# A change to a kernel

A Trainium2 kernel in Tile for eight cores. Each change is traced through the code before it is run; then its result is given, and at the end why.

## The inputs

From the reference program:

~~~python
kernel_name = 'mk_cond_resid_d2_seqx_r4_6558fc'
~~~

The reference program's inputs, by name, type and shape, before any split over the cores:

~~~text
x: bfloat16 [2, 1024, 256]
cond_256: bfloat16 [2, 64]
L0_cond_q_right: bfloat16 [4, 64]
L0_cond_spectral_gate: bfloat16 [1, 1, 1, 64]
L1_cond_Wq: bfloat16 [256, 256]
L1_cond_Wk: bfloat16 [256, 256]
L1_cond_Wv: bfloat16 [256, 256]
L1_cond_Wo: bfloat16 [256, 256]
L1_cond_g1w: bfloat16 [256, 64]
L1_cond_g1b: bfloat16 [256]
L1_cond_b1w: bfloat16 [256, 64]
L1_cond_b1b: bfloat16 [256]
L1_cond_g2w: bfloat16 [256, 64]
L1_cond_g2b: bfloat16 [256]
L1_cond_b2w: bfloat16 [256, 64]
L1_cond_b2b: bfloat16 [256]
L1_cond_gate_w: bfloat16 [1024, 256]
L1_cond_hid_w: bfloat16 [1024, 256]
L1_cond_out_w: bfloat16 [256, 1024]
~~~

## The kernel

This version passes the check below. Lines that stand in the diff are not repeated here, as marked.

~~~python
import ml_dtypes
import numpy as np
from contextlib import ExitStack
import concourse.bass as bass
from concourse import mybir
from concourse.libnrt import PhysicalAddress
from concourse.replica_groups import get_dma_mask_from_physical, logical_to_physical_core_id
BF = mybir.dt.bfloat16
F32 = mybir.dt.float32
I32 = mybir.dt.int32
ACT = mybir.ActivationFunctionType
OP = mybir.AluOpType
AX = mybir.AxisListType
ET = mybir.EngineType
D_LO, D_HI = 1e-20, 1e30
def input_shard_spec():
    own = ("core_b", "hbm")
    return {
        "x": ("core_a", own, None),
        "L1_cond_gate_w": (own, None),
        "L1_cond_hid_w": (own, None),
        "L1_cond_out_w": (None, own),
    }
C_ID, C_DG, C_EYE, C_MSK, C_SEL = 0, 128, 192, 200, 208
N_SEL = 32
C_END = C_SEL + 2 * N_SEL
def _const_table():
    ls = np.array([[0, -1, -1, -1], [1, 0, -1, 1], [1, 1, 0, -1], [1, -1, 1, 0]], np.float32)
    rx = np.zeros((4, 4, 4), np.float32)
    rx[0] = np.eye(4)
    rx[1] = [[0, -1, 0, 0], [1, 0, 0, 0], [0, 0, 0, 1], [0, 0, -1, 0]]
    rx[2] = [[0, 0, -1, 0], [0, 0, 0, -1], [1, 0, 0, 0], [0, 1, 0, 0]]
    rx[3] = [[0, 0, 0, -1], [0, 0, 1, 0], [0, -1, 0, 0], [1, 0, 0, 0]]
    rx[1:] *= -1.0
    tab = np.zeros((128, C_END), np.float32)
    tab[:, C_ID:C_ID + 128] = np.eye(128)
    eye = np.eye(4)
    for p in range(128):
        jj = p // 64
        tab[p, C_DG + p % 64] = 1.0
        for i in range(4):
            for jt in range(2):
                tab[p, C_EYE + i * 2 + jt] = eye[i, 2 * jt + jj]
        tab[p, C_MSK + p // 16] = 0.25
    for jj in range(2):
        s = tab[:, C_SEL + jj * N_SEL:]
        s[0, 0:16] = eye.reshape(16)
        s[1, 0:16] = ls.reshape(16)
        for i in range(4):
            for jt in range(2):
                s[2 + i, 16 + jt * 4:20 + jt * 4] = rx[i].T[2 * jt + jj]
        s[0, 24] = s[1, 25] = 1.0
        for i in range(4):
            s[2 + i, 28 + i] = 1.0
    return tab
def kernel(tc, ins, outs):
    nc = tc.nc
    x = ins["x"].rearrange("b t d -> (b t) d")
    out = outs[0].rearrange("b t d -> (b t) d")
    W = lambda n: ins["L1_cond_" + n]
    table = nc.inline_tensor(_const_table().astype(ml_dtypes.bfloat16), name="const_table")
    pe, a, v, g, sp = nc.tensor, nc.scalar, nc.vector, nc.gpsimd, nc.sync
    with ExitStack() as es:
        cp = es.enter_context(tc.tile_pool(name="cp", bufs=1))
        wk = es.enter_context(tc.tile_pool(name="wk", bufs=2))
        pp = es.enter_context(tc.tile_pool(name="pp", bufs=7))
        ps = es.enter_context(tc.tile_pool(name="ps", bufs=1, space=bass.MemoryType.PSUM))
        ct = lambda shape, dt, name: cp.tile(shape, dt, name=name)
        wt_ = lambda shape, dt, name: wk.tile(shape, dt, tag=name, name=name)
        ntile = [0]
        def bank(b, nb=1):
            ntile[0] += 1
# ... lines 73 to 86 stand in the diff
        gt = ct([1, 64], BF, "gt")
        tab = ct([128, C_END], BF, "tab")
        xs = ct([128, 2, 256], BF, "xs")
        gw = ct([128, 4, 2, 64], BF, "gw")
        gb = ct([128, 4, 2], BF, "gb")
        tb = ct([128, 64], BF, "tb")
        wn = {n: ct([128, 2, 256], BF, n) for n in ["Wq", "Wk", "Wv", "Wo", "gate_w", "hid_w", "out_w"]}
        qp = lambda n: W(n).rearrange("(q p) d -> p q d", p=128)
        qb = lambda n: W(n).rearrange("(q p) -> p q", p=128)
        sp.dma_start(out=tab[:], in_=table[:, :])
        a.dma_start(out=qn[0:2], in_=ins["cond_256"][:, :])
        sp.dma_start(out=qn[2:6], in_=ins["L0_cond_q_right"][:, :])
        a.dma_start(out=gt[:], in_=ins["L0_cond_spectral_gate"].rearrange("a b c d -> (a b c) d"))
        a.dma_start(out=wn["Wv"][:], in_=qp("Wv"))
        a.preload_act_table_set("natural_log_exp_and_others")
        sp.dma_start(out=xs[:], in_=x.rearrange("(q p) d -> p q d", p=128))
        for i, n in enumerate(["g1", "b1"]):
            g.dma_start(out=gw[:, i], in_=qp(n + "w"))
        for i, n in enumerate(["g1", "b1"]):
            g.dma_start(out=gb[:, i], in_=qb(n + "b"))
        bat = sp.snap(sp.partition_id() // 4)
        sp.dma_start(out=tb[:], in_=ins["cond_256"][bass.ds(bat, 1), :].partition_broadcast(128))
        sp.dma_start(out=wn["Wq"][:], in_=qp("Wq"))
        sp.dma_start(out=wn["Wk"][:], in_=qp("Wk"))
        for n in ["gate_w", "hid_w", "out_w", "Wo"]:
            sp.dma_start(out=wn[n][:], in_=qp(n))
        for i, n in ((2, "g2"), (3, "b2")):
            sp.dma_start(out=gw[:, i], in_=qp(n + "w"))
            sp.dma_start(out=gb[:, i], in_=qb(n + "b"))
        ident = tab[:, C_ID:C_ID + 128]
        jk = ct([128, 512], BF, "jk")
        VA = ct([128, 544], BF, "VA")
        VAv = VA[:].rearrange("p (k h d) -> p k h d", k=2, h=16)
        v.memset(jk[:], 0.0)
        jones = ct([128, 128], BF, "jones")
        v.memset(jones[:], 1.0)
        mean = ct([128, 128], BF, "mean")
        v.memset(mean[:], 1.0 / 256)
        mhalf = ct([128, 1], F32, "mhalf")
        v.memset(mhalf[:], -0.5)
        v.memset(VAv[:, :, :, 16:17], 1.0)
        epsn = ct([128, 1], F32, "epsn")
        epsq = ct([128, 1], F32, "epsq")
        v.memset(epsn[:], 1e-6)
        v.memset(epsq[:], 1e-8)
        def warm(k, tile, n=512):
            for _ in range(k):
                pe.matmul(tile[:, 0:n], jk[:, 0:128], jk[:, 0:n], start=True, stop=True)
        oJ = bank(7)
        warm(5, oJ)
        mf = ct([128, 8], F32, "mf")
        g.tensor_copy(mf[:], tab[:, C_MSK:C_MSK + 8])
        tq = bank(0)
        for jj in range(2):
            r = slice(64 * jj, 64 * jj + 64)
            pe.matmul(tq[r, 0:N_SEL], qn[:], tab[0:6, C_SEL + jj * N_SEL:C_SEL + (jj + 1) * N_SEL],
                      start=True, stop=True)
        tg = bank(1)
        for jj in range(2):
            r = slice(64 * jj, 64 * jj + 64)
            pe.matmul(tg[r, 0:1], gt[:], jones[0:1, 0:1], start=True, stop=True)
        qs = ct([128, N_SEL], F32, "qs")
        v.tensor_copy(qs[:], tq[:, 0:N_SEL])
        sq = ct([128, 2, 4], F32, "sq")
        q8 = qs[:, 24:32].rearrange("p (a b) -> p a b", a=2)
        v.tensor_mul(sq[:], q8, q8)
        nn = ct([128, 2], F32, "nn")
        lnn = ct([128, 2], F32, "lnn")
        lns = ct([128, 1], F32, "lns")
        rs = ct([128, 1], F32, "rs")
        prod = ct([128, 4, 2, 4], F32, "prod")
        Lb = qs[:, 0:16].rearrange("p (i o k) -> p i o k", i=4, o=1).broadcast_to([128, 4, 2, 4])
        Rb = qs[:, 16:24].rearrange("p (o j k) -> p o j k", o=1, j=2).broadcast_to([128, 4, 2, 4])
        M8 = ct([128, 8], F32, "M8")
        v.tensor_reduce(nn[:], sq[:], AX.X, OP.add)
        a.activation(lnn[:], nn[:], ACT.Ln, bias=epsq[:], accum_out=lns[:])
        a.activation(rs[:], lns[:], ACT.Exp, scale=-0.5)
        v.tensor_tensor(prod[:], Lb, Rb, OP.mult)
        v.tensor_reduce(M8[:].rearrange("p (i j) -> p i j", i=4), prod[:], AX.X, OP.add)
        v.tensor_scalar(M8[:], M8[:], tg[:, 0:1], None, OP.mult)
        M = ct([128, 4, 2], BF, "M")
        v.scalar_tensor_tensor(M[:].rearrange("p i j -> p (i j)"), M8[:], rs[:], tab[:, C_EYE:C_EYE + 8],
                               OP.mult, OP.add)
        A = ct([128, 2, 256], BF, "A")
        A2 = ct([128, 2, 256], BF, "A2")
        dg = tab[:, C_DG:C_DG + 64].rearrange("p (o c) -> p o c", o=1).broadcast_to([128, 4, 64])
        for jt in range(2):
            v.tensor_tensor(A[:, jt].rearrange("p (i c) -> p i c", i=4), dg,
                            M[:, :, jt:jt + 1].broadcast_to([128, 4, 64]), OP.mult)
        gains, gprods, bbs = [], [], []
        def gain_products(s):
            gp = ct([128, 4, 64], F32, f"gprod{s}")
            g.tensor_tensor(gp[:], gw[:, 2 * s:2 * s + 2].rearrange("p a q d -> p (a q) d"),
                            tb[:].rearrange("p (o d) -> p o d", o=1).broadcast_to([128, 4, 64]), OP.mult)
            gprods.append(gp)
        def gain_sums(s):
            gs = ct([128, 4], F32, f"gs{s}")
            v.tensor_reduce(gs[:], gprods[s][:], AX.X, OP.add)
            v.tensor_tensor(gs[:], gs[:], gb[:, 2 * s:2 * s + 2].rearrange("p a q -> p (a q)"), OP.add)
            gains.append(gs)
        gain_products(0)
        def transpose4(src, t16):
            for i in range(2):
                for q in range(2):
                    pe.transpose(t16[:, i * 256 + q * 128:i * 256 + q * 128 + 128],
                                 src[:, q, i * 128:(i + 1) * 128], ident)
        flat = lambda t: t.rearrange("p a b -> p (a b)")
        xT = ct([128, 2, 256], BF, "xT")
        wt = {n: ct([128, 2, 256], BF, n + "T") for n in ["Wq", "Wk", "Wv", "Wo"]}
        FW = ct([128, 3, 512], BF, "FW")
        warm(1, oJ)
        t = bank(2)[:].bitcast(BF)
        transpose4(xs, t)
        warm(3, oJ, 256)
        a.copy(flat(xT[:]), t[:, 0:512])
        tq16 = bank(3)[:].bitcast(BF)
        tk16 = bank(2)[:].bitcast(BF)
        KT = ct([128, 2, 256], BF, "KT")
        Qs = ct([128, 2, 2, 128], BF, "Qs")
        QP = ct([128, 2, 2, 8, 128], BF, "QP")
        xn = ct([128, 2, 256], BF, "xn")
        tsl = [slice(q * 128, (q + 1) * 128) for q in range(2)]
        x1T = [bank(4 + q)[:, 0:256] for q in range(2)]
        tv16 = bank(6)[:].bitcast(BF)
        def mean_square(dst, sqs):
            for i in range(2):
                pe.matmul(dst, mean[:], sqs[:, i * 128:(i + 1) * 128], start=i == 0, stop=i == 1)
        def ln_exp(src, eps, name):
            ln = wt_([128, 128], F32, "ln")
            inv = wt_([128, 128], F32, name)
            a.activation(ln[:], src, ACT.Ln, bias=eps)
            a.activation(inv[:], ln[:], ACT.Exp, scale=-0.5)
            return inv
        for q in range(2):
            for c in range(2):
                for i in range(2):
                    pe.matmul(x1T[q][:, c * 128:(c + 1) * 128], A[:, i, c * 128:(c + 1) * 128], xT[:, i, tsl[q]],
                              start=i == 0, stop=i == 1)
        sqs = [wt_([128, 256], BF, "sqs") for q in range(2)]
        for q in range(2):
            a.activation(sqs[q][:], x1T[q], ACT.Square)
        transpose4(wn["Wq"], tq16)
        ms = [bank(0)[:, 0:128], bank(1)[:, 0:128]]
        mean_square(ms[0], sqs[0])
        transpose4(wn["Wk"], tk16)
        mean_square(ms[1], sqs[1])
        gain_sums(0)
        v.tensor_copy(flat(wt["Wq"][:]), tq16[:, 0:512])
        bbb = ct([128, 2, 128], BF, "bbb")
        for i in range(2):
            g.tensor_scalar(bbb[:, i], jones[:], gains[0][:, 2 + i:3 + i], None, OP.mult)
        v.tensor_copy(flat(wt["Wk"][:]), tk16[:, 0:512])
        t7 = bank(7)
        inv1 = [ln_exp(ms[q], epsn[:], "inv") for q in range(2)]
        transpose4(wn["Wv"], tv16)
        warm(3, t7, 256)
        a.copy(flat(wt["Wv"][:]), tv16[:, 0:512])
        def own_xn(q, chunks=(0, 1)):
            for i in chunks:
                v.scalar_tensor_tensor(xn[:, i, tsl[q]], x1T[q][:, i * 128:(i + 1) * 128], gains[0][:, i:i + 1],
                                       inv1[q][:], OP.mult, OP.mult)
        pr = {}
        def bias_proj(nm, c, dst):
            for i in range(2):
                pe.matmul(dst, wt[nm][:, i, c * 128:(c + 1) * 128], bbb[:, i], start=i == 0, stop=False)
        def own_proj(q, nm, c, dst):
            for i in range(2):
                pe.matmul(dst, wt[nm][:, i, c * 128:(c + 1) * 128], xn[:, i, tsl[q]], start=False, stop=i == 1)
        def q_masks(lt, c, hs, eng):
            for h in hs:
                if eng is a:
                    a.activation(QP[:, lt, c, h], Qs[:, lt, c], ACT.Copy, scale=mf[:, h:h + 1])
                else:
                    eng.tensor_scalar(QP[:, lt, c, h], Qs[:, lt, c], tab[:, C_MSK + h:C_MSK + h + 1], None, OP.mult)
        def own_v(q, t):
            for i in range(2):
                pe.matmul(t[:, 0:256], bbb[:, i], wt["Wv"][:, i], start=i == 0, stop=False)
            for i in range(2):
                pe.matmul(t[:, 0:256], xn[:, i, tsl[q]], wt["Wv"][:, i], start=False, stop=i == 1)
        def own_v_out(vb):
            v.tensor_copy(VAv[:, :, :, 0:16], vb[:].rearrange("p (k h d) -> p k h d", k=2, h=16))
        def keys(slot, c, kt):
            if slot == 0:
                return KT[:, c, kt * 128:(kt + 1) * 128]
            return KR[:, slot - 1, c * 256 + kt * 128:c * 256 + kt * 128 + 128]
        def vals(slot, kt, h):
            if slot == 0:
                return VAv[:, kt, h, :]
            return VR[:, slot - 1, kt * 272 + h * 17:kt * 272 + h * 17 + 17]
# ... lines 276 to 315 stand in the diff
            transpose4(wn[nm], t16)
        def weight_out(nm):
            dst = flat(wt["Wo"][:]) if nm == "Wo" else FW[:, ("gate_w", "hid_w", "out_w").index(nm)]
            v.tensor_copy(dst, twt[nm][:, 0:512])
        def arms(engines):
            for arm in tc.SwitchCoreId(engines, n=512):
                r = arm.logical % 8
                yield arm, r, lambda d: logical_to_physical_core_id(
                    (arm.logical - r + d) % 128, arm.node_id_4, trn_type="TRN2")
        def send_to_batch(pairs, sem):
            for arm, r, phys in arms([ET.Pool]):
                for s in range(1, 4):
                    dst = phys(r // 4 * 4 + (r + s) % 4)
                    pa = PhysicalAddress.from_phys(dst, node_id=arm.node_id_4)
                    mask = get_dma_mask_from_physical(arm.pa.phys, dst)
                    for src, land_ in pairs:
                        cc.remote_dma(land_[:, 3 - s], src, remote_sem=sem, pid=pa.pnc, routing_id=pa.rid,
                                      dma_engine_mask=mask)
        OT = ct([128, 2, 256], BF, "OT")
# ... lines 335 to 453 stand in the diff
        def part(nm, i):
            for q in range(2):
                pe.transpose(twt[nm][:, i * 256 + q * 128:i * 256 + q * 128 + 128],
                             wn[nm][:, q, i * 128:(i + 1) * 128], ident)
# ... lines 458 to 474 stand in the diff
        bias_proj("Wq", 1, qc1)
        own_xn(0)
        own_proj(0, "Wk", 0, kc0)
        own_proj(0, "Wq", 0, qc0)
        own_proj(0, "Wq", 1, qc1)
        own_xn(1, (0,))
        a.copy(KT[:, 0, tsl[0]], kc0)
        v.tensor_copy(Qs[:, 0, 0], qc0)
        kc1 = bank(4)
        bias_proj("Wk", 1, kc1[:, tsl[0]])
        own_proj(0, "Wk", 1, kc1[:, tsl[0]])
        q_masks(0, 0, range(3), v)
        q_masks(0, 0, (3, 4, 5), a)
        own_xn(1, (1,))
        kr = bank(6)
        bias_proj("Wk", 0, kr[:, 0:128])
        vb = bank(2)
        for i in range(2):
            pe.matmul(vb[:, 0:256], bbb[:, i], wt["Wv"][:, i], start=i == 0, stop=False)
        scores(0)
        own_proj(1, "Wk", 0, kr[:, 0:128])
        q_masks(0, 0, (6, 7), v)
        v.tensor_copy(KT[:, 0, tsl[1]], kr[:, 0:128])
        v.tensor_copy(Qs[:, 0, 1], qc1)
        bias_proj("Wk", 1, kc1[:, tsl[1]])
        own_proj(1, "Wk", 1, kc1[:, tsl[1]])
        scores(1)
        q_masks(0, 1, range(4), v)
        q_masks(0, 1, (5, 6, 7), g)
        v.tensor_copy(KT[:, 1], kc1[:, 0:256])
        for i in range(2):
            pe.matmul(vb[:, 0:256], xn[:, i, tsl[0]], wt["Wv"][:, i], start=False, stop=i == 1)
        t7 = t7[:].bitcast(BF)
        for i in range(n):
            probs(i)
            if i + 2 < n:
                scores(i + 2)
            if i == 0:
                own_v(1, vb[:, 256:512])
                q_masks(0, 1, (4,), v)
                own_v_out(vb)
            if i == 1:
                qr = bank(5)
                for c in range(2):
                    bias_proj("Wq", c, qr[:, c * 128:(c + 1) * 128])
                    own_proj(1, "Wq", c, qr[:, c * 128:(c + 1) * 128])
                v.tensor_copy(Qs[:, 1], qr[:, 0:256].rearrange("p (c l) -> p c l", c=2))
                q_masks(1, 0, range(8), v)
                q_masks(1, 1, range(4), v)
            if i == 2:
# ... lines 525 to 531 stand in the diff
                send_to_batch(((KT[:].rearrange("p c m -> p (c m)"), KR), (VA[:], VR)), kvsem)
                q_masks(1, 1, range(4, 8), g)
                cc.wait_inc(kvsem, 6 * 16, acquire=[KR[:], VR[:]])
                gain_products(1)
                g.tensor_scalar(A2[:], A[:], 2.0, None, OP.mult)
            if i == 8:
# ... lines 538 to 602 stand in the diff
            for lt in range(2):
                O[lt] = bank(6 + lt)
                for h in range(16):
                    c, hh = h // 8, h % 8
                    S = bank(3 * (h % 2), 2)
                    for s in range(4):
                        mv = KT[:, c, :] if s == 0 else KR[:, s - 1, c * 256:c * 256 + 256]
                        pe.matmul(S[:, s * 256:(s + 1) * 256], QP[:, lt, c, hh], mv, start=True, stop=True)
                    mx = wt_([128, 1], F32, "mx")
                    v.tensor_reduce(mx[:], S[:], AX.X, OP.max)
                    v.tensor_scalar(mx[:], mx[:], -1.0, None, OP.mult)
                    P = pp.tile([128, 1536], BF, tag="P", name="P")
                    a.activation(P[:, 0:1024], S[:], ACT.Exp, bias=mx[:])
                    t16 = bank(2 + 3 * (h % 2))[:].bitcast(BF)
                    for k in range(8):
                        pe.transpose(t16[:, k * 128:(k + 1) * 128], P[:, k * 128:(k + 1) * 128], ident)
                    PT = pp.tile([128, 1536], BF, tag="P", name="PT")
                    v.tensor_copy(PT[:, 0:1024], t16)
# ... lines 621 to 627 stand in the diff
                T.h1()
                T.square_act()
# ... lines 630 to 660 stand in the diff
~~~

## The check

Each version is built for the chip and then run in the instruction-level simulator with its race detector on. The run must end, and the outputs must be finite and agree with the reference within bounds. A version can fail by a data race, a semaphore race, a deadlock, NaN or inf, wrong values, a read of memory that it has not written, or a refusal by the build. The simulator fills memory that was never written with NaN and refuses most reads of bytes that still belong to an earlier tile. Tile gives a tile its slot at its first write; tiles of one tag take their slots in the order in which the code first writes them, while other ready work may be reordered; a deadlock over slots is found when the kernel is built. The race detector takes semaphore waits and drains, with what follows from them, as order. Queue order serves between TensorE's matmuls and transposes, except in the row-tile case below; on another engine it does not order a compute instruction's write after an earlier compute instruction's read, whatever the distance. It also counts as data races, when nothing orders them, two engines on one PSUM bank and 32-partition quadrant, reads included; two matmuls from different row tiles of one tiling mode into one bank and quadrant; and two Pool instructions in which different Q7 cores both read or both write the same 16 partitions, the cores being counted from each operand's start partition. A wait on an engine's compute instruction covers its earlier compute instructions. Most reads of SBUF or PSUM bytes last written under another tensor's name are refused, padding included.

## Change 1, to the kernel above

~~~diff
--- before.py
+++ after.py
@@ -73,14 +73,14 @@
             return ps.tile([128, 512 * nb], F32, name=f"ps{ntile[0]}", offset=b * 2048)
         landA = ct([128, 8, 256], BF, "landA")
         landB = ct([128, 8, 258], BF, "landB")
-        landR = ct([128, 8, 256], BF, "landR")
+        landR = ct([128, 8, 512], BF, "landR")
         v.memset(landB[:, :, 256:257], 1.0)
         KR = ct([128, 3, 512], BF, "KR")
         VR = ct([128, 3, 544], BF, "VR")
         FR = ct([128, 3, 1536], BF, "FR")
         cc = es.enter_context(tc.collective(replica_groups=[list(range(8))],
-                                            shared_outs=[landA[:], landB[:], landR[:], KR[:], VR[:], FR[:]], sems=5))
-        kvsem, fsem, semA, semB, semR = cc.sems
+                                            shared_outs=[landA[:], landB[:], landR[:], KR[:], VR[:], FR[:]], sems=6))
+        kvsem, fsem, semA, semB, semC, semR = cc.sems
         main = tc.manual_schedule(engines={ET.PE, ET.Activation, ET.DVE, ET.Pool, ET.SP})
         main.__enter__()
         qn = ct([6, 64], BF, "qn")
@@ -276,40 +276,72 @@
         def fw(n, s):
             j = ("gate_w", "hid_w", "out_w").index(n)
             return (FW[:, j] if s == 0 else FR[:, s - 1, j * 512:(j + 1) * 512]).rearrange("p (i m) -> p i m", i=2)
-        own = [[(0, kt, 0, 0, hf) for kt in range(2) for hf in range(2)] +
-               [(0, kt, 0, 1, hf) for hf in range(2) for kt in range(2)],
-               [(0, kt, 1, c, hf) for c in range(2) for hf in range(2) for kt in range(2)]]
-        rem = [[(s, kt, lt, c, hf) for s in range(1, 4) for kt in range(2) for c in range(2) for hf in range(2)]
-               for lt in range(2)]
-        units = own[0] + own[1] + rem[0] + rem[1]
-        sizes = [1, 1, 2, 2, 2] + [2, 3, 3] + [3] * 8 + [3] * 7 + [2, 1]
+        ownA = [(0, kt, 0, hf) for kt in range(2) for hf in range(2)] + [(0, kt, 1, hf) for hf in range(2) for kt in range(2)]
+        remA = [(s, kt, c, hf) for s in range(1, 4) for kt in range(2) for c in range(2) for hf in range(2)]
         tiles, k = [], 0
-        for w in sizes:
-            tiles.append(units[k:k + w])
+        for w in [1, 1, 2, 2, 2]:
+            tiles.append(ownA[k:k + w])
             k += w
+        pair0 = len(tiles)
+        tiles += [[(0, kt, sub, 0, 8)] for sub in range(2) for kt in range(2)]
+        tiles += [remA[k:k + 3] for k in range(0, 24, 3)]
+        iA = len(tiles) - 1
+        rem = [(s, kt) for s in range(1, 4) for kt in range(2)]
+        tiles += [[(s, kt, 0, 0, 8)] for s, kt in rem]
+        iB = len(tiles) - 1
+        tiles += [[(s, kt, 1, 0, 8)] for s, kt in rem[:-1]] + [[rem[-1] + (1, h, 4)] for h in (0, 4)]
         n = len(tiles)
-        St, Pt, O, ndone = {}, {}, {}, {0: 0, 1: 0}
-        tile_of = {u: (i, j) for i, us in enumerate(tiles) for j, u in enumerate(us)}
+        St, Pt, O = {}, {}, {}
+        ndone, nall = {"A": 0, "B": 0, "C": 0}, {"A": 128, "B": 64, "C": 64}
+        def paired(i):
+            return len(tiles[i][0]) == 5
+        def width(i):
+            return 128 * tiles[i][0][4] if paired(i) else 512 * len(tiles[i])
         def scores(i):
-            S = St[i] = bank(3 * (i % 2), len(tiles[i]))
-            for j, (s, kt, lt, c, hf) in enumerate(tiles[i]):
+            S = St[i] = bank(3 * (i % 2), (width(i) + 511) // 512)
+            if paired(i):
+                (s, kt, sub, h0, nh), = tiles[i]
+                for c in range(2):
+                    pe.matmul(S[:, c * nh * 64:(c + 1) * nh * 64].rearrange("p (h l) -> p h l", h=nh), keys(s, c, kt),
+                              QP[:, 1, c, h0:h0 + nh, sub * 64:sub * 64 + 64], start=True, stop=True)
+                return
+            for j, (s, kt, c, hf) in enumerate(tiles[i]):
                 pe.matmul(S[:, j * 512:(j + 1) * 512], keys(s, c, kt),
-                          QP[:, lt, c, hf * 4:hf * 4 + 4].rearrange("p h l -> p (h l)"), start=True, stop=True)
+                          QP[:, 0, c, hf * 4:hf * 4 + 4].rearrange("p h l -> p (h l)"), start=True, stop=True)
         def probs(i):
-            w = len(tiles[i]) * 512
-            P = Pt[i] = pp.tile([128, 1536], BF, tag="P", name="P")
-            a.activation(P[:, 0:w], St.pop(i)[:, 0:w], ACT.Exp)
-        def weighted(us):
-            for u in us:
-                s, kt, lt, c, hf = u
-                i, j = tile_of[u]
-                if lt not in O:
-                    O[lt] = bank(6 + lt)
+            if paired(i) and tiles[i][0][0] == 0:
+                P = ct([128, 1024], BF, f"P{i}")
+            else:
+                P = pp.tile([128, 1536], BF, tag="P", name="P")
+            Pt[i] = P
+            src, dst = St.pop(i)[:, 0:width(i)], P[:, 0:width(i)]
+            if paired(i):
+                src = src.rearrange("p (c h l) -> p c h l", c=2, l=64)
+                dst = dst.rearrange("p (h c l) -> p c h l", c=2, l=64)
+            a.activation(dst, src, ACT.Exp)
+        def weighted(i):
+            key = "BC"[tiles[i][0][2]] if paired(i) else "A"
+            if key not in O:
+                O[key] = bank({"A": 6, "B": 7, "C": 2}[key])
+            if paired(i):
+                (s, kt, sub, h0, nh), = tiles[i]
+                P = Pt[i][:, 0:nh * 128].rearrange("p (h m) -> p h m", h=nh)
+                if s == 0:
+                    V = VAv[:, kt]
+                else:
+                    V = VR[:, s - 1, kt * 272:(kt + 1) * 272].rearrange("p (h d) -> p h d", h=16)
+                V = V.rearrange("p (c h) d -> p h c d", c=2)
+                for h in range(h0, h0 + nh):
+                    pe.matmul(O[key][:, h * 34:(h + 1) * 34].rearrange("p (c d) -> p c d", c=2), P[:, h - h0], V[:, h],
+                              start=ndone[key] == 0, stop=ndone[key] == nall[key] - 1)
+                    ndone[key] += 1
+                return
+            for j, (s, kt, c, hf) in enumerate(tiles[i]):
                 for hh in range(4):
                     h = c * 8 + hf * 4 + hh
-                    pe.matmul(O[lt][:, h * 17:(h + 1) * 17], Pt[i][:, j * 512 + hh * 128:j * 512 + hh * 128 + 128],
-                              vals(s, kt, h), start=ndone[lt] == 0, stop=ndone[lt] == 127)
-                    ndone[lt] += 1
+                    pe.matmul(O["A"][:, h * 17:(h + 1) * 17], Pt[i][:, j * 512 + hh * 128:j * 512 + hh * 128 + 128],
+                              vals(s, kt, h), start=ndone["A"] == 0, stop=ndone["A"] == 127)
+                    ndone["A"] += 1
         twt = {}
         def weight_tr(nm, t16):
             twt[nm] = t16
@@ -335,119 +367,143 @@
         xn2 = ct([128, 2, 256], BF, "xn2")
         act = ct([128, 8, 256], BF, "act")
         resA, resB = landA[:, 0], landB[:, 0]
-        okt = ct([128, 2, 16], BF, "okt")
+        okt = ct([128, 32], BF, "okt")
         k4 = lambda t: t.rearrange("p (k l) -> p k l", k=4)
         class Tail:
-            def __init__(self, lt):
-                self.lt = lt
-                self.ls = slice(lt * 128, (lt + 1) * 128)
+            def __init__(self, key, q0, w, dst, rows, ok0):
+                self.key, self.w, self.dst, self.rows, self.ok0 = key, w, dst, rows, ok0
+                self.ls = slice(q0, q0 + w)
                 self.hv, self.e = {}, {}
             def norm(self):
-                Ov = self.Ov = O[self.lt][:, 0:272].rearrange("p (h d) -> p h d", h=16)
-                rec = wt_([128, 16, 1], F32, "rec")
-                v.reciprocal(rec[:], Ov[:, :, 16:17])
-                On = self.On = wt_([128, 256], BF, "On")
-                v.tensor_tensor(On[:].rearrange("p (h d) -> p h d", h=16), Ov[:, :, 0:16],
-                                rec[:].broadcast_to([128, 16, 16]), OP.mult)
+                nh = self.nh = 16 if self.w == 128 else 8
+                Ov = O[self.key][:, 0:272].rearrange("p (h d) -> p h d", h=nh)
+                self.den = Ov[:, :, 16:17]
+                rec = wt_([128, 16, 1], F32, "rec")[:, 0:nh]
+                v.reciprocal(rec, self.den)
+                On = self.On = wt_([128, 256], BF, "On")[:, 0:nh * 16]
+                Onv = On.rearrange("p (h d) -> p h d", h=nh)
+                if self.w == 128:
+                    v.tensor_tensor(Onv, Ov[:, :, 0:16], rec.broadcast_to([128, 16, 16]), OP.mult)
+                    return
+                for c in range(2):
+                    r = slice(c * 64, c * 64 + 64)
+                    v.tensor_tensor(Onv[r], Ov[r, :, c * 17:c * 17 + 16], rec[r].broadcast_to([64, 8, 16]), OP.mult)
             def check(self):
-                ok = wt_([128, 16, 1], F32, "ok")
-                v.tensor_scalar(ok[:], self.Ov[:, :, 16:17], D_LO, None, OP.is_ge)
-                v.scalar_tensor_tensor(okt[:, self.lt].rearrange("p (h o) -> p h o", o=1),
-                                       self.Ov[:, :, 16:17], D_HI, ok[:], OP.is_le, OP.mult)
+                ok = wt_([128, 16, 1], F32, "ok")[:, 0:self.nh]
+                v.tensor_scalar(ok, self.den, D_LO, None, OP.is_ge)
+                v.scalar_tensor_tensor(okt[:, self.ok0:self.ok0 + self.nh].rearrange("p (h o) -> p h o", o=1),
+                                       self.den, D_HI, ok, OP.is_le, OP.mult)
             def tr(self, b):
+                w = self.w
                 t16 = bank(b)[:].bitcast(BF)
                 for i in range(2):
-                    pe.transpose(t16[:, i * 128:(i + 1) * 128], self.On[:, i * 128:(i + 1) * 128], ident)
-                v.tensor_copy(OT[:, :, self.ls], t16[:, 0:256].rearrange("p (i l) -> p i l", i=2))
+                    if w == 128:
+                        pe.transpose(t16[:, i * 128:(i + 1) * 128], self.On[:, i * 128:(i + 1) * 128], ident)
+                    else:
+                        r = slice(i * 64, i * 64 + 64)
+                        pe.transpose(t16[:, r], self.On[r, 0:128], ident[r, r])
+                v.tensor_copy(OT[:, :, self.ls], t16[:, 0:2 * w].rearrange("p (i l) -> p i l", i=2))
             def h0(self, b):
-                self.h = bank(b)[:, 0:256]
+                w = self.w
+                self.h = bank(b)[:, 0:2 * w]
                 for c in range(2):
                     for i in range(2):
-                        pe.matmul(self.h[:, c * 128:(c + 1) * 128], A[:, i, c * 128:(c + 1) * 128],
+                        pe.matmul(self.h[:, c * w:(c + 1) * w], A[:, i, c * 128:(c + 1) * 128],
                                   xT[:, i, self.ls], start=c == 0 and i == 0, stop=False)
             def h1(self):
+                w = self.w
                 for c in range(2):
                     for i in range(2):
-                        pe.matmul(self.h[:, c * 128:(c + 1) * 128], wt["Wo"][:, i, c * 128:(c + 1) * 128],
+                        pe.matmul(self.h[:, c * w:(c + 1) * w], wt["Wo"][:, i, c * 128:(c + 1) * 128],
                                   OT[:, i, self.ls], start=False, stop=c == 1 and i == 1)
             def square_act(self):
-                self.sq = wt_([128, 256], BF, "sqs")
-                a.activation(self.sq[:], self.h, ACT.Square)
-                hs = wt_([128, 256], F32, "hs")
-                a.copy(hs[:], self.h)
-                self.h = hs[:]
+                self.sq = wt_([128, 256], BF, "sqs")[:, 0:2 * self.w]
+                a.activation(self.sq, self.h, ACT.Square)
+                hs = wt_([128, 256], F32, "hs")[:, 0:2 * self.w]
+                a.copy(hs, self.h)
+                self.h = hs
             def square_dve(self):
-                hs = wt_([128, 256], F32, "hs")
-                v.tensor_copy(hs[:], self.h)
-                self.h = hs[:]
-                self.sq = wt_([128, 256], BF, "sqs")
-                v.tensor_tensor(self.sq[:], hs[:], hs[:], OP.mult)
+                hs = wt_([128, 256], F32, "hs")[:, 0:2 * self.w]
+                v.tensor_copy(hs, self.h)
+                self.h = hs
+                self.sq = wt_([128, 256], BF, "sqs")[:, 0:2 * self.w]
+                v.tensor_tensor(self.sq, hs, hs, OP.mult)
             def rms_pool(self, b):
+                w = self.w
                 t = bank(b)
                 for i in range(2):
-                    pe.matmul(t[:, 0:1], self.sq[:, i * 128:(i + 1) * 128], mean[:, 0:1], start=i == 0, stop=i == 1)
-                ss = wt_([128, 1], F32, "ss")
-                self.inv1 = wt_([128, 1], F32, "inv1")
-                v.tensor_scalar(ss[:], t[:, 0:1], 1e-6, None, OP.add)
-                g.tensor_tensor(self.inv1[:], ss[:], mhalf[:], OP.pow)
+                    pe.matmul(t[0:w, 0:1], self.sq[:, i * w:(i + 1) * w], mean[:, 0:1], start=i == 0, stop=i == 1)
+                ss = wt_([128, 1], F32, "ss")[0:w]
+                self.inv1 = wt_([128, 1], F32, "inv1")[0:w]
+                v.tensor_scalar(ss, t[0:w, 0:1], 1e-6, None, OP.add)
+                g.tensor_tensor(self.inv1, ss, mhalf[0:w], OP.pow)
             def spread(self, b):
-                dgi = wt_([128, 128], BF, "dgi")
-                v.tensor_scalar(dgi[:], ident, self.inv1[:], None, OP.mult)
-                self.inv = bank(b)[:, 0:128]
-                pe.matmul(self.inv, jones[:], dgi[:], start=True, stop=True)
-            def xn(self):
-                us = [wt_([128, 128], F32, f"u{i}") for i in range(2)]
+                w = self.w
+                dgi = wt_([128, 128], BF, "dgi")[0:w, 0:w]
+                v.tensor_scalar(dgi, ident[0:w, 0:w], self.inv1, None, OP.mult)
+                self.inv = bank(b)[:, 0:w]
+                pe.matmul(self.inv, jones[0:w, :], dgi, start=True, stop=True)
+            def xn(self, with_act=False):
+                w = self.w
+                us = [wt_([128, 128], F32, f"u{i}")[:, 0:w] for i in range(2)]
                 for i in range(2):
-                    v.scalar_tensor_tensor(us[i][:], self.h[:, i * 128:(i + 1) * 128], gains[1][:, i:i + 1], self.inv,
+                    v.scalar_tensor_tensor(us[i], self.h[:, i * w:(i + 1) * w], gains[1][:, i:i + 1], self.inv,
                                            OP.mult, OP.mult)
-                if self.lt == 0:
-                    v.tensor_scalar(xn2[:, 0, self.ls], us[0][:], gains[1][:, 2:3], None, OP.add)
+                if with_act:
+                    a.activation(xn2[:, 0, self.ls], us[0], ACT.Identity, bias=gains[1][:, 2:3])
                 else:
-                    a.activation(xn2[:, 0, self.ls], us[0][:], ACT.Identity, bias=gains[1][:, 2:3])
-                v.tensor_scalar(xn2[:, 1, self.ls], us[1][:], gains[1][:, 3:4], None, OP.add)
-            def proj(self, nm, hf, b, ks=range(4)):
-                if 0 in ks:
-                    self.hv[nm, hf] = bank(b)
-                t = self.hv[nm, hf]
+                    v.tensor_scalar(xn2[:, 0, self.ls], us[0], gains[1][:, 2:3], None, OP.add)
+                v.tensor_scalar(xn2[:, 1, self.ls], us[1], gains[1][:, 3:4], None, OP.add)
+            def proj(self, nm, part, b, ks=None):
+                w, ks = self.w, part if ks is None else ks
+                if ks[0] == part[0]:
+                    self.hv[nm, part[0]] = bank(b)
+                t = self.hv[nm, part[0]]
                 for k in ks:
-                    w = fw(nm, hf * 2 + k // 2)
+                    wk_ = fw(nm, k // 2)
+                    o = (k - part[0]) * w
                     for i in range(2):
-                        pe.matmul(t[:, k * 128:(k + 1) * 128], w[:, i, (k % 2) * 128:(k % 2) * 128 + 128],
+                        pe.matmul(t[:, o:o + w], wk_[:, i, (k % 2) * 128:(k % 2) * 128 + 128],
                                   xn2[:, i, self.ls], start=i == 0, stop=i == 1)
-            def keep(self, nm, hf):
-                k = ct([128, 512], F32, f"{nm}{hf}")
-                v.tensor_copy(k[:], self.hv[nm, hf][:])
-                self.hv[nm, hf] = k
-            def silu(self, hf):
-                self.e[hf] = wt_([128, 512], F32, "e")
-                a.activation(self.e[hf][:], self.hv["gate_w", hf][:], ACT.Silu)
-            def silu_out(self, hf, parts=1):
-                w = 4 // parts
-                for k in range(0, 4, w):
-                    v.tensor_tensor(act[:, hf * 4 + k:hf * 4 + k + w, self.ls], k4(self.e[hf][:])[:, k:k + w],
-                                    k4(self.hv["hid_w", hf][:])[:, k:k + w], OP.mult)
+            def keep(self, nm, part):
+                k = ct([128, 512], F32, f"{nm}{self.key}{part[0]}")
+                v.tensor_copy(k[:], self.hv[nm, part[0]][:])
+                self.hv[nm, part[0]] = k
+            def silu(self, part):
+                e = self.e[part[0]] = wt_([128, 512], F32, f"e{self.key}")
+                m = len(part) * self.w
+                a.activation(e[:, 0:m], self.hv["gate_w", part[0]][:, 0:m], ACT.Silu)
+            def silu_out(self, part, pieces=1):
+                w, m = self.w, len(part) // pieces
+                for k in range(0, len(part), m):
+                    cols = slice(k * w, (k + m) * w)
+                    v.tensor_tensor(act[:, part[k]:part[k] + m, self.ls],
+                                    self.e[part[0]][:, cols].rearrange("p (k l) -> p k l", k=m),
+                                    self.hv["hid_w", part[0]][:, cols].rearrange("p (k l) -> p k l", k=m), OP.mult)
             def y0(self, b):
-                self.y = bank(b)
+                self.y = bank(b)[self.rows, 0:256]
                 for i in range(2):
-                    pe.matmul(self.y[:, 0:256], xT[:, i, self.ls], A2[:, i], start=i == 0, stop=False)
-                    pe.matmul(self.y[:, 0:256], OT[:, i, self.ls], wt["Wo"][:, i], start=False, stop=False)
-            def y1(self, hf):
-                for k in range(hf * 4, hf * 4 + 4):
-                    pe.matmul(self.y[:, 0:256], act[:, k, self.ls], fw("out_w", k // 2)[:, k % 2],
-                              start=False, stop=k == 7)
+                    pe.matmul(self.y, xT[:, i, self.ls], A2[:, i], start=i == 0, stop=False)
+                    pe.matmul(self.y, OT[:, i, self.ls], wt["Wo"][:, i], start=False, stop=False)
+            def y1(self, part):
+                for k in part:
+                    pe.matmul(self.y, act[:, k, self.ls], fw("out_w", k // 2)[:, k % 2], start=False, stop=k == 7)
             def out(self, eng):
-                dst = (resA, resB[:, 0:256])[self.lt]
                 if eng is a:
-                    a.copy(dst, self.y[:, 0:256])
+                    a.copy(self.dst, self.y)
                 else:
-                    v.tensor_copy(dst, self.y[:, 0:256])
-        TA, TB = Tail(0), Tail(1)
+                    v.tensor_copy(self.dst, self.y)
+        H0, H1, ALL = range(4), range(4, 8), range(8)
+        lo, hi, full = slice(0, 64), slice(64, 128), slice(0, 128)
+        TA = Tail("A", 0, 128, resA, full, 0)
+        TB = Tail("B", 128, 64, resB[lo, 0:256], lo, 16)
+        TC = Tail("C", 192, 64, resB[hi, 0:256], hi, 24)
         slots = {i: [] for i in range(n)}
         def at(i, *fs):
             slots[i] += fs
-        iA = max(tile_of[u][0] for u in rem[0])
-        late = own[1]
-        lag = {0: [], 1: tiles[0], 2: tiles[1] + tiles[2]}
+        todo = {i: [i] for i in range(n)}
+        todo.update({0: [], 1: [0], 2: [1, 2], 5: [], 6: [], 7: [], 8: [], 9: [9], 10: [5, 10], 11: [6, 11],
+                     iA + 2: [iA + 2, 7], iA + 3: [iA + 3, 8]})
         def late_weights():
             t = bank(7)[:].bitcast(BF)
             twt["out_w"], twt["Wo"] = t[:, 0:512], t[:, 512:1024]
@@ -458,17 +514,17 @@
         at(5, lambda: weight_out("gate_w"), lambda: weight_out("hid_w"), late_weights, lambda: part("out_w", 0))
         at(6, lambda: part("out_w", 1), lambda: part("Wo", 0))
         at(7, lambda: part("Wo", 1), lambda: weight_out("out_w"), lambda: weight_out("Wo"), lambda: gain_sums(1))
-        for j in range(4):
-            at(8 + j, lambda j=j: weighted(late[2 * j:2 * j + 2]))
         at(iA, TA.norm, TA.check)
         at(iA + 1, lambda: TA.tr(6))
         at(iA + 2, lambda: TA.h0(6), TA.h1, TA.square_dve)
         at(iA + 3, lambda: TA.rms_pool(6))
-        at(iA + 4, lambda: TA.spread(6), TA.xn)
-        at(iA + 5, lambda: TA.proj("gate_w", 0, 6, (0, 1)))
-        at(iA + 6, lambda: TA.proj("gate_w", 0, 6, (2, 3)), lambda: TA.keep("gate_w", 0))
-        at(iA + 7, lambda: TA.proj("hid_w", 0, 6, (0, 1)))
-        at(iA + 8, lambda: TA.proj("hid_w", 0, 6, (2, 3)))
+        at(iA + 5, lambda: TA.spread(6), TA.xn)
+        at(iB, TB.norm, TB.check)
+        at(iB + 1, lambda: TA.proj("gate_w", H0, 6))
+        at(iB + 2, lambda: TA.keep("gate_w", H0), lambda: TB.tr(5))
+        at(iB + 3, lambda: TB.h0(7), TB.h1, TB.square_dve)
+        at(iB + 4, lambda: TA.proj("hid_w", H0, 6), lambda: TB.rms_pool(5))
+        at(iB + 6, lambda: TB.spread(5), TB.xn)
         qc0, kc0, qc1 = bank(0)[:, 0:128], bank(2)[:, 0:128], bank(1)[:, 0:128]
         bias_proj("Wk", 0, kc0)
         bias_proj("Wq", 0, qc0)
@@ -525,7 +581,8 @@
                 weight_tr("gate_w", t7[:, 0:512])
             if i == 3:
                 weight_tr("hid_w", t7[:, 512:1024])
-            weighted(lag.get(i, tiles[i] if i not in (5, 6, 7) else []))
+            for j in todo[i]:
+                weighted(j)
             for f in slots[i]:
                 f()
             if i == 1:
@@ -538,65 +595,70 @@
                 send_to_batch(((FW[:].rearrange("p j m -> p (j m)"), FR),), fsem)
                 cc.wait_inc(fsem, 3 * 16, acquire=[FR[:]])
         a.preload_act_table_set("silu_and_others")
-        TB.norm()
-        TB.h0(0)
-        TA.proj("gate_w", 1, 1)
-        TA.proj("hid_w", 1, 2, (0, 1))
-        TB.check()
-        TB.tr(3)
-        TA.silu(0)
-        TA.silu(1)
-        TA.proj("hid_w", 1, 2, (2, 3))
-        TB.h1()
-        TB.square_act()
-        TA.silu_out(0)
-        TA.silu_out(1)
-        TA.y0(5)
-        TB.rms_pool(4)
-        TB.y0(7)
-        TA.y1(0)
-        t6 = bank(6)
-        TB.spread(4)
-        TB.xn()
-        TA.y1(1)
-        warm(1, t6)
+        TC.norm()
+        TC.h0(0)
+        TA.proj("gate_w", H1, 1)
+        TB.proj("gate_w", ALL, 4)
+        TC.check()
+        TC.tr(3)
+        TA.silu(H0)
+        TB.silu(ALL)
+        TC.h1()
+        TC.square_act()
+        TA.silu(H1)
+        TB.proj("hid_w", ALL, 5)
+        TA.silu_out(H0)
+        TC.rms_pool(3)
+        TA.proj("hid_w", H1, 7)
+        TB.silu_out(range(8), 2)
+        TA.silu_out(H1)
+        TA.y0(2)
+        TB.y0(4)
+        TC.y0(6)
+        TA.y1(H0)
+        TC.spread(3)
+        TC.xn(True)
+        TA.y1(H1)
         TA.out(a)
-        tcnt = bank(6)
-        pe.matmul(tcnt[:, 0:32], jones[:], okt[:].rearrange("p a h -> p (a h)"), start=True, stop=True)
+        TB.y1(ALL)
+        TB.out(a)
+        tcnt = bank(3)
+        pe.matmul(tcnt[:, 0:32], jones[:], okt[:], start=True, stop=True)
         cnt = ct([128, 1], F32, "cnt")
         cnti = ct([1, 1], I32, "cnti")
-        TB.proj("gate_w", 0, 3)
-        TB.proj("hid_w", 0, 0)
-        TB.silu(0)
+        TC.proj("gate_w", H0, 0)
+        TC.proj("hid_w", H0, 5)
+        TC.silu(H0)
         v.tensor_reduce(cnt[:], tcnt[:, 0:32], AX.X, OP.add)
         v.tensor_copy(cnti[:], cnt[0:1])
-        v.tensor_scalar(resB[:, 256:258], cnt[:].broadcast_to([128, 2]), 4095.5, None, OP.is_ge)
-        TB.proj("gate_w", 1, 1)
-        TB.silu(1)
-        TB.proj("hid_w", 1, 2)
-        TB.silu_out(0)
-        TB.y1(0)
-        TB.silu_out(1, 2)
-        TB.y1(1)
-        TB.out(a)
-        def send_to_root(land_, src, sem, arm, r, phys):
+        v.tensor_scalar(resB[hi, 256:258], cnt[hi].broadcast_to([64, 2]), 4095.5, None, OP.is_ge)
+        TC.proj("gate_w", H1, 1)
+        TC.silu(H1)
+        TC.proj("hid_w", H1, 7)
+        TC.silu_out(H0)
+        TC.y1(H0)
+        TC.silu_out(H1)
+        TC.y1(H1)
+        TC.out(a)
+        def send_to_root(dst, src, sem, arm, r, phys):
             root = phys(0)
             pa = PhysicalAddress.from_phys(root, node_id=arm.node_id_4)
-            cc.remote_dma(land_[:, r], src, remote_sem=sem, pid=pa.pnc, routing_id=pa.rid,
+            cc.remote_dma(dst, src, remote_sem=sem, pid=pa.pnc, routing_id=pa.rid,
                           dma_engine_mask=get_dma_mask_from_physical(arm.pa.phys, root))
-        def root_wait(land_, sem, phys):
+        def root_wait(dst, sem, phys, times=1):
             nrecv = sum(get_dma_mask_from_physical(phys(s), phys(0)).bit_count() for s in range(1, 8))
-            cc.wait_inc(sem, nrecv, acquire=[land_[:, 1:8]])
-        halves = out.rearrange("(r q p) d -> q p r d", p=128, q=2)
-        def store(q, land_):
-            sp.dma_start(out=halves[q], in_=land_[:, :, 0:256])
+            cc.wait_inc(sem, nrecv * times, acquire=[dst])
+        orows = out.rearrange("(r t) d -> t r d", t=256)
         for arm, r, phys in arms([ET.Pool, ET.SP]):
             if r == 0:
                 cc.wait_entry_barrier(synchronizes=[landA[:]])
-                root_wait(landA, semA, phys)
-                store(0, landA)
+                root_wait(landA[:, 1:8], semA, phys)
+                sp.dma_start(out=orows[0:128], in_=landA[:])
+                root_wait(landB[lo, 1:8], semB, phys)
+                sp.dma_start(out=orows[128:192], in_=landB[lo, :, 0:256])
             else:
-                send_to_root(landA, resA, semA, arm, r, phys)
+                send_to_root(landA[:, r], resA, semA, arm, r, phys)
+                send_to_root(landB[lo, r, 0:256], resB[lo, 0:256], semB, arm, r, phys)
         main.__exit__(None, None, None)
         good = nc.values_load(cnti[0:1, 0:1], min_val=0, max_val=4096)
         with tc.If(good < 4096):
@@ -621,7 +683,7 @@
                     for k in range(8):
                         pe.matmul(O[lt][:, h * 17:(h + 1) * 17], PT[:, k * 128:(k + 1) * 128], vals(k // 2, k % 2, h),
                                   start=(h == 0 and k == 0), stop=(h == 15 and k == 7))
-                T = Tail(lt)
+                T = Tail(lt, lt * 128, 128, (resA, resB[:, 0:256])[lt], full, 0)
                 T.norm()
                 T.tr(3)
                 T.h0(4)
@@ -630,31 +692,33 @@
                 T.rms_pool(5)
                 T.spread(5)
                 T.xn()
-                for hf in range(2):
+                for hf in (H0, H1):
                     T.proj("gate_w", hf, 0)
                     T.proj("hid_w", hf, 1)
                     T.silu(hf)
                     T.silu_out(hf)
                 T.y0(2)
-                T.y1(0)
-                T.y1(1)
+                T.y1(ALL)
                 T.out(a)
         for arm, r, phys in arms([ET.Pool, ET.SP]):
             if r == 0:
                 cc.wait_entry_barrier(synchronizes=[landB[:]])
-                root_wait(landB, semB, phys)
-                store(1, landB)
-                root_wait(landR, semR, phys)
+                root_wait(landB[hi, 1:8], semC, phys)
+                sp.dma_start(out=orows[192:256], in_=landB[hi, :, 0:256])
+                root_wait(landR[:, 1:8], semR, phys, 2)
             else:
-                send_to_root(landB, resB, semB, arm, r, phys)
-                send_to_root(landR, resA, semR, arm, r, phys)
-        allok = ct([1, 1], F32, "allok")
-        alloki = ct([1, 1], I32, "alloki")
-        v.tensor_reduce(allok[:], landB[0:1, :, 256], AX.X, OP.min)
-        v.tensor_copy(alloki[:], allok[:])
-        fine = nc.values_load(alloki[0:1, 0:1], engines=[ET.SP], min_val=0, max_val=1)
+                send_to_root(landB[hi, r], resB[hi], semC, arm, r, phys)
+                send_to_root(landR[:, r, 0:256], resA, semR, arm, r, phys)
+                send_to_root(landR[:, r, 256:512], resB[:, 0:256], semR, arm, r, phys)
+        allok = ct([128, 1], F32, "allok")
+        alloki = ct([128, 1], I32, "alloki")
+        v.tensor_reduce(allok[hi], landB[hi, :, 256], AX.X, OP.min)
+        v.tensor_copy(alloki[hi], allok[hi])
+        fine = nc.values_load(alloki[64:65, 0:1], engines=[ET.SP], min_val=0, max_val=1)
         with tc.If(fine < 1):
             for arm, r, phys in arms([ET.SP]):
                 if r == 0:
-                    sp.dma_start(out=halves[0][:, 0], in_=resA)
-                    sp.dma_start(out=halves[0][:, 1:8], in_=landR[:, 1:8])
+                    sp.dma_start(out=orows[0:128, 0], in_=resA)
+                    sp.dma_start(out=orows[0:128, 1:8], in_=landR[:, 1:8, 0:256])
+                    sp.dma_start(out=orows[128:256, 0], in_=resB[:, 0:256])
+                    sp.dma_start(out=orows[128:256, 1:8], in_=landR[:, 1:8, 256:512])
~~~

### Trace

1. Hunks in order.
   - landR goes from 256 to 512 columns; `sems=6` adds semC.
   - Units are rebuilt: query tile 0 is key A. Query tile 1 becomes two 64-query halves, B and C, with heads c*8+h of both c paired in one tile.
   - `scores`, `probs` and `weighted` gain paired forms. O uses banks A=6, B=7, C=2, and four new `ct` tiles `P5`..`P8` appear.
   - `okt` becomes flat. `Tail` takes key, q0, w, dst, rows and ok0, and `norm`, `tr`, `h0`, `rms_pool`, `spread`, `proj`, `silu` and `y0` are sized by w. The tag `e` becomes `e{key}`.
   - Slots and `todo` are rewritten, using banks 5, 6 and 7 for TA and TB.
   - The ending is reordered for TA, TB and TC on banks 0 to 7; sends and stores are split by partition half.
   - The fallback uses the new `Tail`, sends landR in two parts on semR, and reads the flag at partition 64.

2. Tile counts. A own: widths 1,1,2,2,2 give tiles 0-4. `pair0` tiles are 5-8: 5 and 6 are sub 0, 7 and 8 are sub 1. `remA` has 24 units in threes, tiles 9-16, so iA=16. B remote is 17-22, so iB=22. C remote is 23-27 plus two half tiles 28 and 29, so n=30. Matmuls: A is 32+96=128; B is 2*8+6*8=64; C is 2*8+5*8+2*4=64. `nall` matches all three.

3. Does `todo` reach every tile once? Tile 0 is taken at trip 1, 1 and 2 at trip 2, 3 and 4 at their own trips. Trips 5-8 are empty, then 9, [5,10], [6,11], 12 to 17, [18,7], [19,8], and 20 to 29. Each tile appears once. Tiles 5-8 live in `ct` storage, so long residence takes no `pp` slot; the `pp` tiles are consumed at their own trip or within a trip or two, below 7 slots.

4. Score banks. `bank(3 * (i % 2), (width(i) + 511) // 512)`: a paired tile with nh=8 is 1024 columns, two banks, 0-1 or 3-4. Does O["C"] in bank 2 meet a score tile? It is first written at trip 18. The last three-bank even tile is 16, read by `probs(16)` at trip 16; later tiles are two banks. Tile 15 is the last in bank 5. O["B"] in bank 7 starts at trip 10, after `weight_out("Wo")` at trip 7 has taken the bank's transposes. These banks are clear.

5. Paired arithmetic. `probs` stores P as (h c l), so `P[:, h - h0]` is 128 stationary columns, c then l. V[:, h] is (c, d), 34 columns. Output row c*64+l has its own head's values in columns c*17..c*17+15. Is `Ov[:, :, 16:17]` a denominator for rows 64-127 too? Column 16 is the ones column of the c=0 head, set by `v.memset(VAv[:, :, :, 16:17], 1.0)`; times the c=1 row it gives that row's own sum. Correct for both halves. `start` on the first matmul clears the bank's bits; later heads overwrite on clear bits.

6. Normalisation operands. `Onv[r]` with r=64:128 reads `Ov[r]` in PSUM and `rec[r]` in SBUF; one PSUM tensor input, legal. On[:, 0:128] is written in both halves, 8*16=128 columns, before `tr` reads it.

7. `tr` for w=64:
   `r = slice(i * 64, i * 64 + 64)`
   `pe.transpose(t16[:, r], self.On[r, 0:128], ident[r, r])`.
   Trip i=0: in_ is partitions 0-63, identity rows 0-63, output 128 partitions, columns 0-63 of bank 5. Trip i=1: in_ is partitions 64-127, identity rows 64-127, output the same 128 partitions, columns 64-127 of bank 5. The values would be right: (h d) rows, l columns, one block per c.
   Is the pair ordered? K is 64 in both, and the Trainium skill's TensorE page says the row of the tile position comes from where the operands start in SBUF: row tile 0 for i=0 and row tile 64 for i=1, same tiling mode. Both write all four quadrants of one bank. The PSUM page of the Trainium skill says different row tiles cannot access one bank at the same time, software must synchronise them, and such writes in one tiling mode into one bank and quadrant raise the collision. Queue order does not serve across row tiles.

8. Does any line put a wait between the two? The loop issues them back to back on `pe`; the only other instruction is `v.tensor_copy(OT[:, :, self.ls], ...)`, after both. Tile's automatic synchronisation gives two TensorE instructions queue order only. On was written by DVE for both halves before; the second transpose may carry a wait on DVE, but that does not wait on the first transpose. Nothing closes this. It occurs in TB.tr(5) at trip 24, and again in TC.tr(3).

9. Does another new matmul do likewise earlier? `pe.matmul(self.inv, jones[0:w, :], dgi, ...)` is K=64 at row 0 only, alone in its bank. `rms_pool` writes `t[0:w, 0:1]` with K=128. `y0` and `y1` use `self.rows` as an output column tile with K=128. None pairs two row tiles.

10. Build side. Added SBUF per partition: landR 4096 bytes, four P tiles 8192, and `e` tags A, B, C, 0, 1 instead of one, four more at 2*2048, 16384; about 28 KiB. The large printed tiles sum far under 208 KiB, so no refusal for space shows. Bank outputs stay within 2 KiB: 272 columns for O, 512 for the (8 x 64) TB projections.

11. Flags. `okt` columns 16 + 8 + 8 = 32, times 128 gives 4096, matching 4095.5. `resB[hi, 256:258]` is written, sent to `landB[hi, r]` and read at `landB[hi, :, 256]`; row 0 of land is resB itself, so the root's own flag is written. semR takes two sends, and `root_wait(..., 2)` doubles the count. The shown counts agree.

12. Weighing: masks, counts, banks and stores close. The remaining fault is certain on every schedule, since the two transposes of `tr` are adjacent with no semaphore between them, and it precedes the outputs. Values would be right, so the race detector is what should refuse it: a data race on bank 5 between row tiles 0 and 64.

Verdict before the run: it fails with a data race (chance of passing: 7 in 100).

### Result

The version failed with a data race.

~~~text
concourse.bass_interp.WorkerRaceCondition: Worker process crashed during simulation: 2 (exit code 1), 3 (exit code 1)
Worker 2 raised bass_rust.PsumBankConflict: PSUM bank conflict (core 1): PE WRITE(ps56_5441) and the earlier PE WRITE(ps56_5441) both use PSUM bank 5, partitions 0-31, and nothing orders them: the earlier instruction is PE instruction #812 and engine PE is only synchronized with PE instructions through #754. PSUM collision: two Tensor Engine matmuls from different row tiles (stationary operands at SBUF partitions 0 and 64, tiling mode 64x128) write the same PSUM bank quadrant (partitions 0-127 and 0-127) without ordering. The PE array runs different row tiles of one tiling mode concurrently; o [cut]
Prior Instruction I-5442 :  PE Matmult out=[dt.bfloat16@ps56_5441_set:[[1024, 128], [1, 64]]] in=[dt.bfloat16@tab_120_set:[[272, 64], [1, 64]], dt.bfloat16@On_5398_set:[[256, 64], [1, 128]]] start_tensor_calc=True stop_tensor_calc=True is_transpose=True tile_size=(64, 128) tile_position=(0, 0) ldweights=False  layer=timed_kernel
Current Instruction I-5443 :  PE Matmult out=[dt.bfloat16@ps56_5441_set+64:[[1024, 128], [1, 64]]] in=[dt.bfloat16@tab_120_set+17472:[[272, 64], [1, 64]], dt.bfloat16@On_5398_set+16384:[[256, 64], [1, 128]]] start_tensor_calc=True stop_tensor_calc=True is_transpose=True tile_size=(64, 128) tile_position=(64, 0) ldweights=False  update:S[PE_88]+=10 layer=timed_kernel
Prior Instruction Traceback:
File "kernel.py", line 587, in kernel
f()
File "kernel.py", line 524, in <lambda>
at(iB + 2, lambda: TA.keep("gate_w", H0), lambda: TB.tr(5))
File "kernel.py", line 404, in tr
pe.transpose(t16[:, r], self.On[r, 0:128], ident[r, r])
~~~

## Trying a fix

Step 7 found it: I-5442 and I-5443 are its two transposes, stationary at partitions 0 and 64 in mode 64x128, both into bank 5 through `TB.tr(5)`. `TC.tr(3)` shares the line. One K=128 transpose of `On[:, 0:128]` yields the same columns without a second row tile.

~~~diff
--- before.py
+++ after.py
@@ -397,10 +397,6 @@
                 w = self.w
                 t16 = bank(b)[:].bitcast(BF)
-                for i in range(2):
-                    if w == 128:
-                        pe.transpose(t16[:, i * 128:(i + 1) * 128], self.On[:, i * 128:(i + 1) * 128], ident)
-                    else:
-                        r = slice(i * 64, i * 64 + 64)
-                        pe.transpose(t16[:, r], self.On[r, 0:128], ident[r, r])
+                for i in range(w // 64):
+                    pe.transpose(t16[:, i * 128:(i + 1) * 128], self.On[:, i * 128:(i + 1) * 128], ident)
                 v.tensor_copy(OT[:, :, self.ls], t16[:, 0:2 * w].rearrange("p (i l) -> p i l", i=2))
             def h0(self, b):
~~~

For w=64 the loop runs once, and row c*64+l of `On` becomes column c*64+l of `t16`, which the copy reads as (i l). With w=128 it still runs twice, both times over all rows. No bank, tile or count changes. What remains is a fault later than trip 24: the reordered ending, the split sends or the flag at partition 64. The printed banks and counts close there, so passing is likely. Chance of passing: 86 in 100.

The patched version passed the check.

The run confirms that the patched version passes as a whole, both 64-query tails included; it was not run on a chip. The patch cures the fault: no second row tile writes the bank, and no wait is added. It gives up only the split into two transposes. The forecast's "No bank, tile or count changes" is false of the count: for w=64 two transposes become one. The fallback's hunks were not tested alone.

## Why change 1 failed

The deciding rule comes from the PSUM page of the Trainium skill: different row tiles of one tiling mode may not access one bank and quadrant at once, and software must order them. Disjoint columns do not help. Before the change `tr` always took all 128 partitions of `On`, so both of its transposes used the same row tile and queue order served.

A chip would be harmed: that page records measured collisions for two TensorE writes from different row tiles, error 1004 at four or more fp32 columns per matmul, silently wrong sums at one or two.

The trace in hindsight. The verdict before the run was right, and steps 7 and 8 decided it.

Step 4 has one false clause, "later tiles are two banks": tiles 28 and 29 have nh=4, so they are 512 columns and one bank each. Its conclusion about bank 2 stands. Step 10 holds on a recount: landR adds 8*256*2 = 4096 bytes, the four P tiles 8192, and the four further tags among `eA`, `eB`, `eC`, `e0`, `e1` 16384, in all 28672 bytes, or 28 KiB.

The patched version passed with the rest of the change in place, so the check found no second fault behind this one.

To carry over. When matmuls or transposes take fewer than 128 contraction partitions, as after a split, check whether any two of them start at different SBUF partitions (row tiles) and write the same PSUM bank and quadrant without a wait between them, disjoint columns or not.
